# A change to a kernel

A Trainium2 kernel in raw Bass. Each change is traced through the code before it is run; then its result is given, and at the end why.

## The inputs

From the reference program:

~~~python
kernel_name = 'mk_flamingo_gated_d2_seqx_r8_f4dd32'
~~~

The reference program's inputs, by name, type and shape:

~~~text
x: float32 [4, 512, 128]
ctx_1024: float32 [4, 154, 128]
mask_BxSxS2_ik1: int32 [4, 512, 154]
g_xattn: float32 [2]
g_ffn: float32 [2]
L0_xattn_Wq: float32 [16, 128, 8]
L0_xattn_Wk: float32 [16, 128, 8]
L0_xattn_Wv: float32 [16, 128, 8]
L0_xattn_Wu: float32 [128, 128]
L0_xattn_bu: float32 [128]
L0_ffn_Wg: float32 [128, 8]
L0_ffn_W1: float32 [8, 128, 256]
L0_ffn_W2: float32 [8, 256, 128]
L1_xattn_Wq: float32 [128, 128]
L1_xattn_bq: float32 [128]
L1_xattn_Wk: float32 [128, 128]
L1_xattn_bk: float32 [128]
L1_xattn_Wv: float32 [128, 128]
L1_xattn_bv: float32 [128]
L1_xattn_Wr: float32 [128, 128]
L1_xattn_br: float32 [128]
L1_ffn_kernel: bfloat16 [128, 128]
L1_ffn_input_scale: float32 [1]
L1_ffn_kernel_scale: float32 [1]
L1_ffn_bias: bfloat16 [128]
~~~

## The kernel

This version passes the check below. Parts that the changes do not touch are left out, as marked.

~~~python
from contextlib import ExitStack
import concourse.bass as bass
from concourse import mybir
P = 128
ALU = mybir.AluOpType
ACT = mybir.ActivationFunctionType
X = mybir.AxisListType.X
F32 = mybir.dt.float32
BF16 = mybir.dt.bfloat16
F16 = mybir.dt.float16
I32 = mybir.dt.int32
U32 = mybir.dt.uint32
H, DK = 16, 8
HG = 4
NG = H // HG
ROWS = P // HG
MROW = 3 * DK
E_N, F_N = 8, 256
FC = E_N * F_N // P
WS = 64.0
MASKED = -1.0e30
EPS = 1e-5
TWO_PI = 6.283185307179586
TWO_PI_HI = 6.28125
TWO_PI_LO = TWO_PI - TWO_PI_HI
PI = 3.1415925
ROUND = 12582912.0
W_COLS = {}
# ... lines 29 to 34 left out
W_TOTAL = _at
W_EARLY = W_COLS["wg"][0]
C_COLS = {"ident": (0, 128), "lo_q": (128, 129), "lo_k": (129, 130), "one": (130, 131), "iota": (131, 139)}
C_TOTAL = 139
def flamingo_gated(nc, x, ctx_t, mask, wts, w1, w2, kern, kbias, consts, out):
    B, S, D = x.shape
    T = ctx_t.shape[2]
    ST = S // P
    T0 = P
    TR = T - T0
    TH = T // 2
# ... lines 46 to 49 left out
    with ExitStack() as stack:
        def sb(name, shape, dt):
            return stack.enter_context(nc.sbuf_tensor(name, shape, dt))
        def sem(name):
            return stack.enter_context(nc.semaphore(name))
# ... lines 55 to 85 left out
        def w(name):
            a, b = W_COLS[name]
            return w_sb[:, a:b]
        def cst(name):
            a, b = C_COLS[name]
            return c_sb[:, a:b]
# ... lines 92 to 102 left out
        bias_t = sb("bias_t", [P, 2, S], BF16)
# ... lines 104 to 114 left out
        xn0_t = sb("xn0_t", [P, S], F32)
# ... lines 116 to 138 left out
        comb_t = sb("comb_t", [P, S], F16)
# ... lines 140 to 153 left out
        fv = sb("fv", [P, ST * D], F32)
        fe = sb("fe", [P, ST * D], I32)
        fc = sb("fc", [P, ST * D], F32)
        fw = sb("fw", [P, ST * D], F32)
        fq = sb("fq", [P, ST * D], F32)
        fo = sb("fo", [P, ST * D], F32)
        fn = sb("fn", [P, ST * D], F32)
        xq = sb("xq", [P, ST, D], BF16)
        xq_t = sb("xq_t", [P, S], BF16)
        y_s = sb("y_s", [P, ST, D], BF16)
        y_sb = sb("y_sb", [P, ST, D], BF16)
        x4 = sb("x4", [P, ST, D], F32)
        ps = stack.enter_context(nc.psum_tensor("ps", [P, 8, 512], F32))
        def bank(n):
            return ps[:, n, :]
        def bank16(n, dt):
            return ps[:, n, :].bitcast(dt)
        ROWB, SCB, AVB, TRB, BA, BB = (0, 1), (2, 3), 4, 5, 6, 7
        def halves(b):
            return ps[:, b:b + 2, :].rearrange("p a (b t) -> p (a b) t", b=2)[:, :, 0:T]
        k_ps, s1_ps = halves(ROWB[0]), halves(BA)
        consts_in, early_in, late_in, ctx_all_in, w1_in, w2_in, kern_in = map(
            sem, ["consts_in", "early_in", "late_in", "ctx_all_in", "w1_in", "w2_in", "kern_in"])
        zeros_set, ones_set, gates_set, kc_mm, kc_ready, z_mm, z_reduced, khat_ready = map(
            sem, ["zeros_set", "ones_set", "gates_set", "kc_mm", "kc_ready", "z_mm", "z_reduced", "khat_ready"])
        attn_w_set, ffn_w_set, dve_setup, v1_mm, v1_ready = map(
            sem, ["attn_w_set", "ffn_w_set", "dve_setup", "v1_mm", "v1_ready"])
        x_loaded, x_res_loaded, ctx_loaded, mask_loaded, stored = map(
            sem, ["x_loaded", "x_res_loaded", "ctx_loaded", "mask_loaded", "stored"])
        dve_step, pool_step = sem("dve_step"), sem("pool_step")
        DVE_START, DVE_LOOP = 16, 32
        POOL_START, POOL_LOOP = 2, 4
        PER = {
            "ctx_rem_ready": 1, "mask_zero": 1, "bias_ready": 1, "bias_tr": 1, "bias_t_ready": 1,
            "k_mm": 1, "k_hi_ready": 1, "k_ready": 1, "v_mm": 1, "v_ready": 1,
            "var0_ready": 1, "rstd0_ready": 1, "xn0_ready": 1, "xn0_tr": 1, "xn0_t_ready": 1,
            "q_mm": NG, "q_hi_ready": NG, "q_ready": NG,
            "max_mm": 2 * NG * ST, "max_done": 2 * NG * ST, "max_tr": NG, "q_shifted": NG,
# ... lines 192 to 195 left out
            "gate_mm": 1, "gate_read": 1, "gap_ready": 1, "e_gap_ready": 1, "comb_ready": 1, "comb_tr": 1,
            "comb_t_ready": 1, "cbc_mm": E_N, "cbc_ready": E_N, "up_mm": FC, "h_ready": FC, "hc_ready": FC,
            "down_mm": FC, "ffn_t_ready": 1, "ffn_tr": 1, "x2_ready": 1,
            "var2_ready": 1, "rstd2_ready": 1, "xn2_ready": 1, "xn2_tr": 1, "xn2_t_ready": 1, "q1_mm": 1,
# ... lines 200 to 204 left out
        SEM = {name: sem(name) for name in PER}
        def at(name, b, k=None):
            return b * PER[name] + (PER[name] if k is None else k)
        rows = [("row_scores", ST * g + s) for g in range(NG) for s in range(ST)]
        for g in reversed(range(NG)):
            rows.insert(ST * g + ST + (1 if g < NG - 1 else 0), ("max_rows", g))
        prep = [("context", 0), ("bias", 0), ("norm_a", 0), ("k_blocks", 0), ("norm_b", 0), ("v_blocks", 0),
                ("bias_t", 0), ("xn0_t", 0), ("queries", 0), ("queries", 1), ("queries", 2), ("queries", 3)]
        def score_steps(g):
            return [("scores", (HG + 1) * g + j) for j in range(HG + 1)]
        attn = (score_steps(0) + score_steps(1) + [("weighted_v", 0), ("av_copy", 0)]
                + score_steps(2) + [("values_back", 0), ("weighted_v", 1), ("av_copy", 1)]
                + score_steps(3) + [("values_back", 1), ("weighted_v", 2), ("av_copy", 2), ("values_back", 2),
                                    ("weighted_v", 3), ("av_copy", 3), ("values_back", 3), ("project", 0)])
        gate = [("norm_a", 1), ("norm_b", 1), ("xn1_t", 0), ("gate", 0), ("top2", 0), ("combine", 0),
                ("comb_t", 0)] + [("spread", e) for e in range(E_N)]
        ffn = [("up", 0)] + [("ffn", f) for f in range(FC)]
        tail = [("ffn_out", 0), ("norm_a", 2), ("norm_b", 2), ("xn2_t", 0), ("q1", 0), ("s1", 0), ("p1_t", 0),
                ("o1", 0), ("norm_a", 3), ("norm_b", 3), ("quantize", 0), ("xq_t", 0), ("y1", 0)]
        BACK = gate + ffn + tail
        def merged(a, b):
            out, n = [], 0
            for k, step in enumerate(a):
                out.append(step)
                while n < len(b) and (n + 1) * len(a) <= (k + 1) * len(b):
                    out.append(b[n])
                    n += 1
            return out + b[n:]
        early_rows, late_rows = rows[:len(rows) // 2], rows[len(rows) // 2:]
        ALL = merged(gate, early_rows) + merged(ffn, late_rows) + merged(attn + prep, tail)
        prep_names, attn_names = {step for step in prep}, {step for step in rows + attn}
        def run(steps, order, b):
            for name, k in order:
                ahead = 2 if (name, k) in prep_names else 1 if (name, k) in attn_names else 0
                if name in steps and not (isinstance(b, int) and b + ahead >= B):
                    steps[name](b + ahead, k)
        def alone(eng):
            eng.wait_ge(consts_in, 16)
        block = stack.enter_context(nc.Block())
        @block.sync
        def _(sp):
            sp.dma_start(x_in[:, :, :], x_v[0, :, :, :]).then_inc(x_loaded, 16)
            sp.dma_start(w_sb[:, 0:W_EARLY], wts[:, 0:W_EARLY]).then_inc(early_in, 16)
            sp.dma_start(ctx_sb[:, :], ctx_t[0, :, :]).then_inc(ctx_loaded, 16)
            sp.dma_start(c_sb[:, :], consts[:, :]).then_inc(consts_in, 16)
            sp.dma_start(mask_sb[:, :, :], mask_v[0, :, :, :]).then_inc(mask_loaded, 16)
            sp.dma_start(w_sb[:, W_EARLY:W_TOTAL], wts[:, W_EARLY:W_TOTAL]).then_inc(late_in, 16)
            sp.dma_start(ctx_all[:, :, :], ctx_t.rearrange("b d t -> d b t")).then_inc(ctx_all_in, 16)
            sp.dma_start(w1_sb[:, :], w1[:, :]).then_inc(w1_in, 16)
            sp.dma_start(kern_sb[:, :], kern[:, :]).then_inc(kern_in, 16)
            sp.dma_start(kbias_sb[:, :], kbias[:, :]).then_inc(kern_in, 16)
            sp.dma_start(x_res[:, :, :], x_v[0, :, :, :]).then_inc(x_res_loaded, 16)
            sp.dma_start(w2_sb[:, :, :], w2.rearrange("p (c d) -> p c d", d=D)).then_inc(w2_in, 16)
            sp.sem_inc(stored, 1)
            def one(b):
                return b if isinstance(b, int) else bass.ds(b, 1)
            def tokens(v, b):
                return v[b, :, :, :] if isinstance(b, int) else v[bass.ds(b, 1), :, :, :].rearrange(
                    "a p s d -> (a p) s d")
            def load_next(b):
                sp.wait_ge(SEM["v_mm"], at("v_mm", b - 1))
                sp.dma_start(ctx_sb[:, :], ctx_t[b, :, :] if isinstance(b, int) else
                             ctx_t[bass.ds(b, 1), :, :].rearrange("a d t -> (a d) t")).then_inc(ctx_loaded, 16)
                sp.wait_ge(SEM["mask_zero"], at("mask_zero", b - 1))
                sp.dma_start(mask_sb[:, :, :], tokens(mask_v, b)).then_inc(mask_loaded, 16)
                sp.wait_ge(SEM["xn0_ready"], at("xn0_ready", b - 1))
                sp.dma_start(x_in[:, :, :], tokens(x_v, b)).then_inc(x_loaded, 16)
            def load_residual(b):
                sp.wait_ge(SEM["x1_ready"], at("x1_ready", b - 1))
                sp.dma_start(x_res[:, :, :], tokens(x_v, b)).then_inc(x_res_loaded, 16)
            def store(b):
                sp.wait_ge(SEM["x4_ready"], at("x4_ready", b))
                sp.dma_start(tokens(out_v, b), x4[:, :, :]).then_inc(stored, 16)
            load_next(1)
            load_residual(1)
            with sp.Fori(0, B - 2) as i:
                load_next(i + 2)
                store(i)
                load_residual(i + 2)
            store(B - 2)
            store(B - 1)
            sp.wait_ge(stored, 16 * B + 1)
        @block.gpsimd
        def _(pool):
            for t in (wq_rep, wk_rep, ctx_rem, kdiag, krem, neg_max, vaug, vrem, comb):
                nc.gpsimd.memset(t[:], 0.0).then_inc(zeros_set, 1)
            nc.gpsimd.memset(bias_rem[:], MASKED).then_inc(zeros_set, 1)
            nc.gpsimd.memset(half_neg[:], -0.5).then_inc(zeros_set, 1)
            nc.gpsimd.memset(eps[:], EPS).then_inc(zeros_set, 1)
            pool.wait_ge(zeros_set, 12)
            nc.gpsimd.memset(vaug[:, :, DK:DK + 1], 1.0).then_inc(ones_set, 1)
            for j in range(HG):
                pool.wait_ge(ones_set, j + 1)
                nc.gpsimd.memset(vrem[ROWS * j:ROWS * j + ROWS, :, j, DK:DK + 1], 1.0).then_inc(ones_set, 1)
            chain = [0, 0]
            def norm_a(b, n):
                pool.wait_ge(SEM[f"var{n}_ready"], at(f"var{n}_ready", b))
                chain[1] += 1
                nc.gpsimd.tensor_tensor(var_e[:, n, :], mv[:, n, :, 1], eps[:, :], ALU.add).then_inc(pool_step, 1)
                pool.wait_ge(pool_step, chain[0] + chain[1])
                nc.gpsimd.tensor_tensor(rstd[:, n, :], var_e[:, n, :], half_neg[:, :], ALU.pow
                                        ).then_inc(SEM[f"rstd{n}_ready"], 1)
            steps = {"norm_a": norm_a}
            run(steps, prep, -2)
            run(steps, prep, -1)
            assert chain[1] == POOL_START
            with pool.Fori(0, B - 2) as i:
                chain[:] = [POOL_START + i * POOL_LOOP, 0]
                run(steps, ALL, i)
            assert chain[1] == POOL_LOOP
            chain[:] = [POOL_START + (B - 2) * POOL_LOOP, 0]
            run(steps, ALL, B - 2)
            run(steps, BACK, B - 1)
        @block.scalar
        def _(act):
            def context_features():
                act.wait_ge(late_in, 16)
                act.wait_ge(kc_mm, 1)
                nc.scalar.activation(kz[:, :, :].rearrange("p (h b) t -> p h (b t)", h=2),
                                     ps[:, BA:BB + 1, 0:2 * T], ACT.Identity, bias=w("bk1")).then_inc(kc_ready, 1)
            def cosines():
                act.wait_ge(z_reduced, 1)
                nc.scalar.activation(khat[:, :, :], kz_n[:, :, :], ACT.Sin).then_inc(khat_ready, 1)
            def context(b, _):
                act.wait_ge(SEM["k_mm"], at("k_mm", b))
                nc.scalar.activation(k_hi[:, :, :], k_ps, ACT.Identity, bias=cst("one")
                                     ).then_inc(SEM["k_hi_ready"], 1)
            def copy_bias(b, _):
                act.wait_ge(SEM["bias_tr"], at("bias_tr", b))
                nc.scalar.activation(bias_t[:, :, :].rearrange("p a s -> p (a s)"), bank16(TRB, BF16), ACT.Copy
                                     ).then_inc(SEM["bias_t_ready"], 1)
            def copy_xn0(b, _):
                act.wait_ge(SEM["xn0_tr"], at("xn0_tr", b))
                nc.scalar.activation(xn0_t[:, :], bank(TRB), ACT.Copy).then_inc(SEM["xn0_t_ready"], 1)
            def queries(b, g):
                act.wait_ge(SEM["q_mm"], at("q_mm", b, g + 1))
                if g >= 2:
                    act.wait_ge(SEM["q_ready"], at("q_ready", b, g - 1))
                nc.scalar.activation(q_hi[:, g % 2, :], bank(SCB[g % 2]), ACT.Copy
                                     ).then_inc(SEM["q_hi_ready"], 1)
            def scores(b, n):
                g, j = divmod(n, HG + 1)
                act.wait_ge(SEM["score_mm"], at("score_mm", b, n + 1))
                if g >= 2 and j == 0:
                    act.wait_ge(SEM["av_mm"], at("av_mm", b, g - 1))
                nc.scalar.activation(probs_t[:, g % 2, j, :], bank(SCB[n % 2]), ACT.Exp
                                     ).then_inc(SEM["probs_ready"], 1)
            def av_copy(b, g):
                act.wait_ge(SEM["av_mm"], at("av_mm", b, g + 1))
                if g >= 2:
                    act.wait_ge(SEM["av_tr"], at("av_tr", b, g - 1))
                nc.scalar.activation(av_t[:, g % 2, :], bank(AVB), ACT.Copy).then_inc(SEM["av_ready"], 1)
            def project(b, _):
                act.wait_ge(SEM["att_tr"], at("att_tr", b))
                nc.scalar.activation(att_t[:, :], bank(TRB), ACT.Copy).then_inc(SEM["att_t_ready"], 1)
            def copy_xn1(b, _):
                act.wait_ge(SEM["xn1_tr"], at("xn1_tr", b))
                nc.scalar.activation(xn_hi[:, :], bank(BA), ACT.Copy).then_inc(SEM["xhi_ready"], 1)
            def top2(b, _):
                act.wait_ge(SEM["gap_ready"], at("gap_ready", b))
                nc.scalar.activation(e_gap[:, :], gap[:, :], ACT.Exp, scale=1.0 / WS
                                     ).then_inc(SEM["e_gap_ready"], 1)
            def comb_turn(b, _):
                act.wait_ge(SEM["comb_tr"], at("comb_tr", b))
                nc.scalar.activation(comb_t[:, :], bank16(BA, F16)[:, 0:S], ACT.Copy
                                     ).then_inc(SEM["comb_t_ready"], 1)
            def spread(b, e):
                act.wait_ge(SEM["cbc_mm"], at("cbc_mm", b, e + 1))
                nc.scalar.activation(cbc[:, e, :], bank((BB, BA)[e % 2]), ACT.Copy).then_inc(SEM["cbc_ready"], 1)
            def silu(b, f):
                act.wait_ge(SEM["up_mm"], at("up_mm", b, f + 1))
                if f >= 3:
                    act.wait_ge(SEM["hc_ready"], at("hc_ready", b, f - 2))
                nc.scalar.activation(h_sb[:, f % 3, :], bank(BA), ACT.Silu, scale=1.0 / WS
                                     ).then_inc(SEM["h_ready"], 1)
            def ffn_step(b, f):
                if f + 1 < FC:
                    silu(b, f + 1)
            def ffn_out(b, _):
                act.wait_ge(SEM["down_mm"], at("down_mm", b))
                nc.scalar.activation(ffn_t[:, :], bank(BB), ACT.Copy).then_inc(SEM["ffn_t_ready"], 1)
            def copy_xn2(b, _):
                act.wait_ge(SEM["xn2_tr"], at("xn2_tr", b))
                nc.scalar.activation(xn_t[:, :], bank(BB), ACT.Copy).then_inc(SEM["xn2_t_ready"], 1)
            def q1(b, _):
                act.wait_ge(SEM["q1_mm"], at("q1_mm", b))
                nc.scalar.activation(q1_t[:, :], bank(BA), ACT.Identity, bias=w("bq1")
                                     ).then_inc(SEM["q1_ready"], 1)
            def s1(b, _):
                act.wait_ge(SEM["nmax1_ready"], at("nmax1_ready", b))
                for s in range(ST):
                    nc.scalar.activation(p1[:, s, :], s1_ps[:, s, :], ACT.Exp, bias=nmax1[:, s:s + 1],
                                         accum_out=sum1[:, s:s + 1]).then_inc(SEM["p1_ready"], 1)
            def copy_p1(b, _):
                act.wait_ge(SEM["p1_tr"], at("p1_tr", b))
                nc.scalar.activation(p1_t[0:TH, 0, :], ps[0:TH, BA, :], ACT.Copy).then_inc(SEM["p1a_ready"], 1)
            def copy_xq(b, _):
                act.wait_ge(SEM["xq_tr"], at("xq_tr", b))
                nc.scalar.activation(xq_t[:, :], bank16(BB, BF16)[:, 0:S], ACT.Copy
                                     ).then_inc(SEM["xq_t_ready"], 1)
            def y1(b, _):
                act.wait_ge(SEM["y1_mm"], at("y1_mm", b))
                nc.scalar.activation(y_s[:, :, :].rearrange("p s d -> p (s d)"), bank(BA), ACT.Copy,
                                     scale=s_prod[:, 0:1]).then_inc(SEM["y1_ready"], 1)
            steps = {
                "context": context, "bias_t": copy_bias, "xn0_t": copy_xn0, "queries": queries, "scores": scores,
                "av_copy": av_copy, "project": project, "xn1_t": copy_xn1, "top2": top2, "comb_t": comb_turn,
                "spread": spread, "up": silu, "ffn": ffn_step, "ffn_out": ffn_out, "xn2_t": copy_xn2, "q1": q1,
                "s1": s1, "p1_t": copy_p1, "xq_t": copy_xq, "y1": y1,
            }
            act.wait_ge(early_in, 16)
            nc.scalar.activation(gates[:, :], w("g"), ACT.Tanh).then_inc(gates_set, 1)
            act.wait_ge(consts_in, 16)
            run(steps, prep, -2)
            context_features()
            cosines()
            run(steps, rows + attn, -1)
            run(steps, prep, -1)
            with act.Fori(0, B - 2) as i:
                run(steps, ALL, i)
            run(steps, ALL, B - 2)
            run(steps, BACK, B - 1)
        @block.vector
        def _(dve):
            setup = [0]
            def set_up(ins):
                setup[0] += 1
                ins.then_inc(dve_setup, 1)
                dve.wait_ge(dve_setup, setup[0])
            def round_e4m3(step, v, n, dst):
                step(nc.vector.tensor_scalar(fe[:, 0:n], v.bitcast(I32), 0x7F800000, None, ALU.bitwise_and))
                step(nc.vector.tensor_scalar(fc[:, 0:n], fe[:, 0:n].bitcast(F32), 2.0 ** -6, 1.5 * 2.0 ** 20,
                                             ALU.max, ALU.mult))
                step(nc.vector.tensor_tensor(fw[:, 0:n], v, fc[:, 0:n], ALU.add))
                step(nc.vector.tensor_tensor(fq[:, 0:n], fw[:, 0:n], fc[:, 0:n], ALU.subtract))
                step(nc.vector.tensor_tensor(fo[:, 0:n], fq[:, 0:n], fq[:, 0:n], ALU.mult))
                step(nc.vector.tensor_scalar(fn[:, 0:n], fo[:, 0:n], 448.0 ** 2, 3.0e38, ALU.is_gt, ALU.mult))
                step(nc.vector.tensor_scalar(fo[:, 0:n], fn[:, 0:n], 3.0e38, 0.0, ALU.mult, ALU.mult))
                return nc.vector.tensor_tensor(dst, fo[:, 0:n], fq[:, 0:n], ALU.add)
            scale = float(DK) ** -0.25
            dve.wait_ge(early_in, 16)
            dve.wait_ge(zeros_set, 12)
            for dst, src in ((wk_rep, "wk0"), (wq_rep, "wq0")):
                for r in range(3):
                    nc.vector.tensor_scalar(dst[:, :, DK * r:DK * r + DK],
                                            w(src).rearrange("p (h k) -> p h k", k=DK), scale, None, ALU.mult)
            dve.wait_ge(consts_in, 16)
            nc.vector.tensor_copy(ident16[:, :], ident)
            nc.vector.tensor_copy(identb[:, :], ident).then_inc(attn_w_set, 1)
            nc.vector.tensor_tensor(sel[:, :, :],
                                    ident[:, 0:E_N].unsqueeze(2).broadcast_to([P, E_N, P]),
                                    ident[:, E_N:2 * E_N].unsqueeze(2).broadcast_to([P, E_N, P]), ALU.add)
            dve.wait_ge(ones_set, HG + 1)
            def cosine_arguments():
                dve.wait_ge(late_in, 16)
                dve.wait_ge(z_mm, 1)
                zf = kz[:, :, :].rearrange("p b t -> p (b t)")
                rf = kz_n[:, :, :].rearrange("p b t -> p (b t)")
                nf = kz_k[:, :, :].rearrange("p b t -> p (b t)")
                set_up(nc.vector.tensor_scalar(kz[:, :, :].rearrange("p (h b) t -> p h (b t)", h=2),
                                               ps[:, BA:BB + 1, 0:2 * T], w("br1"), None, ALU.add))
                set_up(nc.vector.tensor_scalar(zf, zf, TWO_PI / 4, None, ALU.add))
                set_up(nc.vector.tensor_scalar(nf, zf, 1.0 / TWO_PI, ROUND, ALU.mult, ALU.add))
                set_up(nc.vector.tensor_scalar(nf, nf, ROUND, None, ALU.subtract))
                set_up(nc.vector.scalar_tensor_tensor(out=rf, in0=nf, scalar=-TWO_PI_HI, in1=zf,
                                                      op0=ALU.mult, op1=ALU.add))
                set_up(nc.vector.scalar_tensor_tensor(out=zf, in0=nf, scalar=-TWO_PI_LO, in1=rf,
                                                      op0=ALU.mult, op1=ALU.add))
                nc.vector.tensor_scalar(rf, zf, PI, -PI, ALU.min, ALU.max).then_inc(z_reduced, 1)
            def second_values():
                dve.wait_ge(v1_mm, 1)
                nc.vector.tensor_tensor(
                    v1[0:TH, :, :, :].rearrange("p b c d -> p (b c) d"),
                    ps[0:TH, BA:BB + 1, :].rearrange("p a (c d) -> p (a c) d", d=D),
                    w("bv1")[0:TH, :].unsqueeze(1).broadcast_to([TH, 2 * B, D]), ALU.add).then_inc(v1_ready, 1)
            def ffn_weights():
                set_up(nc.vector.tensor_scalar(wg_s[:, :], w("wg"), WS, None, ALU.mult))
                set_up(nc.vector.tensor_copy(wg_hi[:, :], wg_s[:, :]))
                nc.vector.tensor_tensor(wg_lo[:, :], wg_s[:, :], wg_hi[:, :], ALU.subtract)
                dve.wait_ge(w1_in, 16)
                w1_hf = w1_hi[:, :, :].rearrange("p c f -> p (c f)")
                w1_lf = w1_lo[:, :, :].rearrange("p c f -> p (c f)")
                set_up(nc.vector.tensor_scalar(w1_s[:, :], w1_sb[:, :], WS, None, ALU.mult))
                set_up(nc.vector.tensor_copy(w1_hf, w1_s[:, :]))
                nc.vector.tensor_tensor(w1_lf, w1_s[:, :], w1_hf, ALU.subtract).then_inc(ffn_w_set, 1)
                set_up(nc.vector.reciprocal(s_inv[:, :], w("s")))
                nc.vector.tensor_tensor(s_prod[:, :], w("s")[:, 0:1], w("s")[:, 1:2], ALU.mult)
                dve.wait_ge(kern_in, 32)
                set_up(nc.vector.tensor_scalar(fv[:, 0:P], kern_sb[:, :], s_inv[:, 1:2], None, ALU.mult))
                set_up(round_e4m3(set_up, fv[:, 0:P], P, kern_q[:, :]))
                dve.wait_ge(gates_set, 1)
            chain = [0, 0]
            def settled(ins):
                chain[1] += 1
                ins.then_inc(dve_step, 1)
                dve.wait_ge(dve_step, chain[0] + chain[1])
            def norm_source(n):
                return (x_in, x1, x2, x3)[n]
            def norm_a(b, n):
                if n == 0:
                    dve.wait_ge(x_loaded, b * 16 + 16)
# ... lines 506 to 514 left out
                last.then_inc(SEM[f"var{n}_ready"], 1)
            def norm_b(b, n):
                dve.wait_ge(SEM[f"rstd{n}_ready"], at(f"rstd{n}_ready", b))
                by = rstd[:, n, :]
                if n == 0:
                    settled(nc.vector.tensor_tensor(rstd_q[:, :], rstd[:, 0, :], keep[:, :], ALU.mult))
                    by = rstd_q
                dst = (xn0, xn, xn, xb)[n]
                for s in range(ST):
                    last = nc.vector.tensor_scalar(dst[:, s, :], norm_source(n)[:, s, :], mv[:, n, s, 0:1],
                                                   by[:, s:s + 1], ALU.subtract, ALU.mult)
                last.then_inc(SEM[f"xn{n}_ready"], 1)
            def context(b, _):
                dve.wait_ge(ctx_loaded, b * 16 + 16)
                nc.vector.tensor_copy(ctx_rem[:, :, 0:TR],
                                      ctx_sb[:, T0:T].unsqueeze(1).broadcast_to([P, HG, TR])
                                      ).then_inc(SEM["ctx_rem_ready"], 1)
            def mask_bias(b, _):
                dve.wait_ge(mask_loaded, b * 16 + 16)
                nc.vector.tensor_scalar(is_zero[:, :, :], mask_sb[:, :, :], 0.0, None, ALU.is_equal
                                        ).then_inc(SEM["mask_zero"], 1)
                dve.wait_ge(SEM["mask_zero"], at("mask_zero", b))
                settled(nc.vector.tensor_reduce(all_zero[:, :], is_zero[:, :, :], X, ALU.min))
                settled(nc.vector.tensor_scalar(keep[:, :], all_zero[:, :], -1.0, 1.0, ALU.mult, ALU.add))
                settled(nc.vector.tensor_scalar(fill[:, :], keep[:, :], MASKED, None, ALU.mult))
                nc.vector.tensor_tensor(bias_st[:, :, :], is_zero[:, :, :],
                                        fill[:, :].unsqueeze(2).broadcast_to([P, ST, T]), ALU.mult)
                for j in range(HG):
                    last = nc.vector.tensor_tensor(bias_rem[:, :, j, 0:TR], is_zero[:, :, T0:T],
                                                   fill[:, :].unsqueeze(2).broadcast_to([P, ST, TR]), ALU.mult)
                last.then_inc(SEM["bias_ready"], 1)
            def k_blocks(b, _):
                dve.wait_ge(SEM["k_hi_ready"], at("k_hi_ready", b))
                for j in range(HG):
                    r = slice(ROWS * j, ROWS * j + ROWS)
                    last = nc.vector.scalar_tensor_tensor(out=kdiag[r, :, j, :], in0=k_hi[r, :, :],
                                                          scalar=cst("lo_k")[r, :], in1=k_ps[r, :, :],
                                                          op0=ALU.mult, op1=ALU.add)
                settled(last)
                for j in range(HG):
                    r = slice(ROWS * j, ROWS * j + ROWS)
                    last = nc.vector.tensor_copy(krem[r, :, j, 0:TR], kdiag[r, :, j, T0:T])
                last.then_inc(SEM["k_ready"], 1)
            def v_blocks(b, _):
                dve.wait_ge(SEM["v_mm"], at("v_mm", b))
                vb = bank(SCB[0])
# ... lines 561 to 566 left out
                last.then_inc(SEM["v_ready"], 1)
            def queries(b, g):
                dve.wait_ge(SEM["q_hi_ready"], at("q_hi_ready", b, g + 1))
                nc.vector.scalar_tensor_tensor(out=qst[:, g, :], in0=q_hi[:, g % 2, :], scalar=cst("lo_q"),
                                               in1=bank(SCB[g % 2]), op0=ALU.mult, op1=ALU.add
                                               ).then_inc(SEM["q_ready"], 1)
            def row_max(b, n):
                g, s = divmod(n, ST)
                for h in range(2):
                    dve.wait_ge(SEM["max_mm"], at("max_mm", b, 2 * n + h + 1))
                    nc.vector.tensor_reduce(
                        neg_max[:, g, s, :].rearrange("p (j r) -> p j r", r=ROWS)[:, 2 * h:2 * h + 2, MROW],
                        bank(ROWB[h])[:, 0:2 * T].rearrange("p (h t) -> p h t", t=T),
                        X, ALU.max, negate=True).then_inc(SEM["max_done"], 1)
            def shift(b, g):
                dve.wait_ge(SEM["max_tr"], at("max_tr", b, g + 1))
                nc.vector.tensor_tensor(qst[:, g, :], qst[:, g, :], bank16(TRB, F16)[:, 0:S], ALU.add
                                        ).then_inc(SEM["q_shifted"], 1)
# ... lines 585 to 602 left out
            def low_part(b, _):
                dve.wait_ge(SEM["xhi_ready"], at("xhi_ready", b))
                nc.vector.tensor_tensor(xn_lo[:, :], bank(BA), xn_hi[:, :], ALU.subtract
                                        ).then_inc(SEM["xlo_ready"], 1)
            def top2(b, _):
                dve.wait_ge(SEM["gate_mm"], at("gate_mm", b))
                nc.vector.tensor_copy(logits[:, :, :], bank(BB)[:, 0:ST * E_N].rearrange("p (s e) -> p s e", e=E_N)
# ... lines 610 to 620 left out
                settled(nc.vector.tensor_copy(top_f[:, :, :], top_i[:, :, 0:2]))
            def combine(b, _):
                dve.wait_ge(SEM["e_gap_ready"], at("e_gap_ready", b))
                settled(nc.vector.tensor_scalar(gw[:, 0, :], e_gap[:, :], 1.0, None, ALU.add))
# ... lines 625 to 650 left out
            def ffn_step(b, f):
                if f + 1 < FC:
                    weigh(b, f + 1)
            def ffn_out(b, _):
                dve.wait_ge(SEM["ffn_tr"], at("ffn_tr", b))
                nc.vector.scalar_tensor_tensor(out=x2[:, :, :].rearrange("p s d -> p (s d)"), in0=bank(BA),
                                               scalar=gates[:, 1:2],
                                               in1=x1[:, :, :].rearrange("p s d -> p (s d)"),
                                               op0=ALU.mult, op1=ALU.add).then_inc(SEM["x2_ready"], 1)
            def s1(b, _):
                dve.wait_ge(SEM["s1_mm"], at("s1_mm", b))
                nc.vector.tensor_reduce(nmax1[:, :], s1_ps, X, ALU.max, negate=True
                                        ).then_inc(SEM["nmax1_ready"], 1)
            def copy_p1(b, _):
                dve.wait_ge(SEM["p1_ready"], at("p1_ready", b))
                settled(nc.vector.reciprocal(r1[:, :], sum1[:, :]))
                nc.vector.tensor_scalar(r1g[:, :], r1[:, :], gates[:, 2:3], None, ALU.mult)
                dve.wait_ge(SEM["p1_tr"], at("p1_tr", b))
                nc.vector.tensor_copy(p1_t[0:TH, 1, :], ps[0:TH, BB, :]).then_inc(SEM["p1b_ready"], 1)
# ... lines 670 to 677 left out
            def quantize(b, _):
                dve.wait_ge(SEM["xn3_ready"], at("xn3_ready", b))
                settled(nc.vector.tensor_scalar(fv[:, :], xb[:, :, :].rearrange("p s d -> p (s d)"),
                                                s_inv[:, 0:1], None, ALU.mult))
                round_e4m3(settled, fv[:, :], ST * D, xq[:, :, :].rearrange("p s d -> p (s d)")
                           ).then_inc(SEM["xq_ready"], 1)
            def y1(b, _):
                dve.wait_ge(SEM["y1_ready"], at("y1_ready", b))
                settled(nc.vector.tensor_tensor(y_sb[:, :, :], y_s[:, :, :],
                                                kbias_sb[:, :].unsqueeze(1).broadcast_to([P, ST, D]), ALU.add))
                dve.wait_ge(stored, b * 16 + 1)
                nc.vector.scalar_tensor_tensor(out=x4[:, :, :], in0=y_sb[:, :, :], scalar=gates[:, 3:4],
                                               in1=x3[:, :, :], op0=ALU.mult, op1=ALU.add
                                               ).then_inc(SEM["x4_ready"], 1)
            steps = {
                "context": context, "bias": mask_bias, "norm_a": norm_a, "norm_b": norm_b, "k_blocks": k_blocks,
                "v_blocks": v_blocks, "queries": queries, "row_scores": row_max, "max_rows": shift,
                "values_back": normalize, "project": project, "xn1_t": low_part, "top2": top2,
                "combine": combine, "up": weigh, "ffn": ffn_step, "ffn_out": ffn_out, "s1": s1, "p1_t": copy_p1,
                "o1": o1, "quantize": quantize, "y1": y1,
            }
            run(steps, prep, -2)
            cosine_arguments()
            run(steps, rows, -1)
            second_values()
            ffn_weights()
            run(steps, attn, -1)
            run(steps, prep, -1)
            assert chain[1] == DVE_START, chain[1]
            with dve.Fori(0, B - 2) as i:
                chain[:] = [DVE_START + i * DVE_LOOP, 0]
                run(steps, ALL, i)
            assert chain[1] == DVE_LOOP, chain[1]
            chain[:] = [DVE_START + (B - 2) * DVE_LOOP, 0]
            run(steps, ALL, B - 2)
            run(steps, BACK, B - 1)
        @block.tensor
        def _(pe):
            def transposes(dst, src, idn):
                for s in range(ST):
                    last = nc.tensor.transpose(dst[:, P * s:P * s + P], src[:, s, :], idn)
                return last
            def context_features():
                pe.wait_ge(late_in, 16)
                pe.wait_ge(ctx_all_in, 16)
                for h in range(2):
                    last = nc.tensor.matmul(ps[:, BA + h, 0:2 * T], w("wk1"),
                                            ctx_all[:, 2 * h:2 * h + 2, :].rearrange("p b t -> p (b t)"),
                                            start=True, stop=True)
                last.then_inc(kc_mm, 1)
            def context_projections():
                pe.wait_ge(kc_ready, 1)
                for h in range(2):
                    last = nc.tensor.matmul(ps[:, BA + h, 0:2 * T], w("wr1"),
                                            kz[:, 2 * h:2 * h + 2, :].rearrange("p b t -> p (b t)"),
                                            start=True, stop=True)
                last.then_inc(z_mm, 1)
            def second_values():
                pe.wait_ge(z_reduced, 1)
                for b in range(B):
                    for c in range(2):
                        o = ps[0:TH, BA + b // 2, D * (2 * (b % 2) + c):D * (2 * (b % 2) + c + 1)]
                        last = nc.tensor.matmul(o, ctx_all[:, b, TH * c:TH * c + TH], w("wv1"),
                                                start=True, stop=True)
                last.then_inc(v1_mm, 1)
            def context(b, _):
                pe.wait_ge(ctx_loaded, b * 16 + 16)
                for g in range(NG):
# ... lines 746 to 753 left out
            def turn_bias(b, _):
                pe.wait_ge(SEM["bias_ready"], at("bias_ready", b))
                t = bank16(TRB, BF16)
                transposes(t[:, 0:S], bias_st[:, :, 0:T0], identb[:, :])
                transposes(t[:, S:2 * S], bias_rem[:, :, :, :].rearrange("p s j r -> p s (j r)"), identb[:, :]
                           ).then_inc(SEM["bias_tr"], 1)
            def turn_xn0(b, _):
                pe.wait_ge(SEM["xn0_ready"], at("xn0_ready", b))
                pe.wait_ge(SEM["bias_t_ready"], at("bias_t_ready", b))
                transposes(bank(TRB), xn0, ident).then_inc(SEM["xn0_tr"], 1)
            def queries(b, g):
                if g == 0:
                    pe.wait_ge(SEM["xn0_t_ready"], at("xn0_t_ready", b))
# ... lines 767 to 769 left out
                nc.tensor.matmul(bank(SCB[g % 2]), wq_rep[:, HG * g:HG * g + HG, :].rearrange("p h r -> p (h r)"),
                                 xn0_t[:, :], start=True, stop=True).then_inc(SEM["q_mm"], 1)
            def row_scores(b, n):
                g, s = divmod(n, ST)
                if s == 0:
# ... lines 775 to 777 left out
                for h in range(2):
# ... lines 779 to 784 left out
                    nc.tensor.matmul(o.rearrange("p (h t) -> p h t", h=2), identb[:, :],
                                     bias_st[:, s, :].unsqueeze(1).broadcast_to([P, 2, T]),
                                     start=False, stop=True).then_inc(SEM["max_mm"], 1)
            def max_rows(b, g):
                pe.wait_ge(SEM["max_done"], at("max_done", b, 2 * ST * (g + 1)))
                if g >= 1:
                    pe.wait_ge(SEM["q_shifted"], at("q_shifted", b, g))
                transposes(bank16(TRB, F16)[:, 0:S], neg_max[:, g, :, :], ident16[:, :]
                           ).then_inc(SEM["max_tr"], 1)
# ... lines 794 to 831 left out
            def turn_xn1(b, _):
                pe.wait_ge(SEM["xn1_ready"], at("xn1_ready", b))
                transposes(bank(BA), xn, ident).then_inc(SEM["xn1_tr"], 1)
# ... lines 835 to 843 left out
            def comb_turn(b, _):
                pe.wait_ge(SEM["comb_ready"], at("comb_ready", b))
                transposes(bank16(BA, F16)[:, 0:S], comb, ident16[:, :]).then_inc(SEM["comb_tr"], 1)
            def spread(b, e):
                if e == 0:
                    pe.wait_ge(SEM["comb_t_ready"], at("comb_t_ready", b))
                if e >= 2:
                    pe.wait_ge(SEM["cbc_ready"], at("cbc_ready", b, e - 1))
                nc.tensor.matmul(bank((BB, BA)[e % 2]), sel[:, e, :], comb_t[:, :], start=True, stop=True
                                 ).then_inc(SEM["cbc_mm"], 1)
# ... lines 854 to 862 left out
            def ffn_step(b, f):
                if f + 1 < FC:
                    up(b, f + 1)
                pe.wait_ge(SEM["hc_ready"], at("hc_ready", b, f + 1))
                nc.tensor.matmul(bank(BB), w2_sb[:, f, :], hc_sb[:, f % 3, :], start=(f == 0),
                                 stop=(f == FC - 1)).then_inc(SEM["down_mm"], 1)
            def ffn_out(b, _):
                pe.wait_ge(SEM["ffn_t_ready"], at("ffn_t_ready", b))
                transposes(bank(BA), ffn_t[:, :].rearrange("p (s q) -> p s q", q=P), ident
                           ).then_inc(SEM["ffn_tr"], 1)
            def turn_xn2(b, _):
                pe.wait_ge(SEM["xn2_ready"], at("xn2_ready", b))
                transposes(bank(BB), xn, ident).then_inc(SEM["xn2_tr"], 1)
            def q1(b, _):
                pe.wait_ge(SEM["xn2_t_ready"], at("xn2_t_ready", b))
                nc.tensor.matmul(bank(BA), w("wq1"), xn_t[:, :], start=True, stop=True
                                 ).then_inc(SEM["q1_mm"], 1)
            def s1(b, _):
                pe.wait_ge(SEM["q1_ready"], at("q1_ready", b))
                for s in range(ST):
                    keys = khat[:, b, :] if isinstance(b, int) else khat[:, bass.ds(b, 1), :].rearrange(
                        "p b t -> p (b t)")
                    last = nc.tensor.matmul(s1_ps[:, s, :], q1_t[:, P * s:P * s + P], keys, start=True, stop=True)
                last.then_inc(SEM["s1_mm"], 1)
# ... lines 887 to 903 left out
            def turn_xq(b, _):
                pe.wait_ge(SEM["xq_ready"], at("xq_ready", b))
                transposes(bank16(BB, BF16)[:, 0:S], xq, identb[:, :]).then_inc(SEM["xq_tr"], 1)
            def y1(b, _):
                pe.wait_ge(SEM["xq_t_ready"], at("xq_t_ready", b))
                for s in range(ST):
                    last = nc.tensor.matmul(bank(BA)[:, D * s:D * s + D], xq_t[:, P * s:P * s + P], kern_q[:, :],
                                            start=True, stop=True)
                last.then_inc(SEM["y1_mm"], 1)
            steps = {
                "context": context, "bias_t": turn_bias, "xn0_t": turn_xn0, "queries": queries,
                "row_scores": row_scores, "max_rows": max_rows, "scores": scores, "weighted_v": weighted_v,
                "values_back": values_back, "project": project, "xn1_t": turn_xn1, "gate": gate_logits,
                "comb_t": comb_turn, "spread": spread, "up": up, "ffn": ffn_step, "ffn_out": ffn_out,
                "xn2_t": turn_xn2, "q1": q1, "s1": s1, "p1_t": turn_p1, "o1": o1, "xq_t": turn_xq, "y1": y1,
            }
            pe.wait_ge(attn_w_set, 1)
            run(steps, prep, -2)
            context_features()
            context_projections()
            run(steps, rows, -1)
            second_values()
            run(steps, attn, -1)
            run(steps, prep, -1)
            pe.wait_ge(v1_ready, 1)
            pe.wait_ge(ffn_w_set, 1)
            pe.wait_ge(w2_in, 16)
            pe.wait_ge(khat_ready, 1)
            with pe.Fori(0, B - 2) as i:
                run(steps, ALL, i)
            run(steps, ALL, B - 2)
            run(steps, BACK, B - 1)
def kernel(**inputs):
    import numpy as _np
    import concourse.bacc as _bacc
    from concourse import mybir as _mybir
    from concourse.bass_utils import run_bass_kernel_spmd as _run
    a = {n: _np.asarray(v) for n, v in inputs.items()}
    def rows(v):
        return _np.broadcast_to(v.reshape(1, -1), (P, v.size))
    def heads(v):
        return v.transpose(1, 0, 2).reshape(P, P)
    parts = {
        "wq0": heads(a["L0_xattn_Wq"]), "wk0": heads(a["L0_xattn_Wk"]), "wv0": heads(a["L0_xattn_Wv"]),
        "wu0": a["L0_xattn_Wu"], "bu0": rows(a["L0_xattn_bu"]),
        "g": rows(_np.stack([a["g_xattn"], a["g_ffn"]], 1)),
        "s": rows(_np.concatenate([a["L1_ffn_input_scale"], a["L1_ffn_kernel_scale"]])),
        "wg": a["L0_ffn_Wg"], "wq1": a["L1_xattn_Wq"], "wk1": a["L1_xattn_Wk"], "wv1": a["L1_xattn_Wv"],
        "wr1": a["L1_xattn_Wr"], "bq1": a["L1_xattn_bq"].reshape(P, 1), "bk1": a["L1_xattn_bk"].reshape(P, 1),
        "br1": a["L1_xattn_br"].reshape(P, 1), "bv1": rows(a["L1_xattn_bv"]),
    }
    wts = _np.concatenate([parts[n] for n in W_COLS], 1)
    row = _np.arange(P) % ROWS
    part = row // DK
    consts = _np.zeros((P, C_TOTAL), _np.float32)
    consts[:, 0:P] = _np.eye(P)
    consts[:, C_COLS["lo_q"][0]] = -(part == 1).astype(_np.float32)
    consts[:, C_COLS["lo_k"][0]] = (row == MROW).astype(_np.float32) - (part == 2)
    consts[:, C_COLS["one"][0]] = row == MROW
    consts[:, slice(*C_COLS["iota"])] = _np.arange(E_N)
    arrays = {
        "x": a["x"],
        "ctx_t": a["ctx_1024"].transpose(0, 2, 1),
        "mask": a["mask_BxSxS2_ik1"],
        "wts": wts,
        "w1": a["L0_ffn_W1"].transpose(1, 0, 2).reshape(P, -1),
        "w2": a["L0_ffn_W2"].reshape(FC, P, P).transpose(1, 0, 2).reshape(P, -1),
        "kern": a["L1_ffn_kernel"],
        "kbias": rows(a["L1_ffn_bias"]),
        "consts": consts,
    }
    arrays = {n: _np.ascontiguousarray(v) for n, v in arrays.items()}
    nc = _bacc.Bacc("TRN2", target_bir_lowering=False, num_devices=1)
    args = [nc.dram_tensor(n, v.shape, _mybir.dt.from_np(v.dtype), kind="ExternalInput").ap()
            for n, v in arrays.items()]
    out = nc.dram_tensor("out", a["x"].shape, F32, kind="ExternalOutput").ap()
    flamingo_gated(nc, *args, out)
    return _run(nc, [arrays], core_ids=[0]).results[0]["out"]
~~~

## The check

Each version is built for the chip and then run in the instruction-level simulator with its race detector on. The run must end, and the outputs must be finite and agree with the reference within bounds. A version can fail by a data race, a semaphore race, a deadlock, NaN or inf, wrong values, a read of memory that it has not written, or a refusal by the build. The simulator fills memory that was never written with NaN and refuses most reads of bytes that still belong to an earlier tile.

## Change 1, to the kernel above

~~~diff
--- before.py
+++ after.py
@@ -157,7 +157,6 @@
         fw = sb("fw", [P, ST * D], F32)
         fq = sb("fq", [P, ST * D], F32)
         fo = sb("fo", [P, ST * D], F32)
-        fn = sb("fn", [P, ST * D], F32)
         xq = sb("xq", [P, ST, D], BF16)
         xq_t = sb("xq_t", [P, S], BF16)
         y_s = sb("y_s", [P, ST, D], BF16)
@@ -181,8 +180,9 @@
         x_loaded, x_res_loaded, ctx_loaded, mask_loaded, stored = map(
             sem, ["x_loaded", "x_res_loaded", "ctx_loaded", "mask_loaded", "stored"])
         dve_step, pool_step = sem("dve_step"), sem("pool_step")
-        DVE_START, DVE_LOOP = 16, 32
-        POOL_START, POOL_LOOP = 2, 4
+        DVE_START, DVE_LOOP = 17, 30
+        POOL_START, POOL_LOOP = 3, 4
+        ROWS_EARLY = 10
         PER = {
             "ctx_rem_ready": 1, "mask_zero": 1, "bias_ready": 1, "bias_tr": 1, "bias_t_ready": 1,
             "k_mm": 1, "k_hi_ready": 1, "k_ready": 1, "v_mm": 1, "v_ready": 1,
@@ -208,35 +208,33 @@
         rows = [("row_scores", ST * g + s) for g in range(NG) for s in range(ST)]
         for g in reversed(range(NG)):
             rows.insert(ST * g + ST + (1 if g < NG - 1 else 0), ("max_rows", g))
-        prep = [("context", 0), ("bias", 0), ("norm_a", 0), ("k_blocks", 0), ("norm_b", 0), ("v_blocks", 0),
-                ("bias_t", 0), ("xn0_t", 0), ("queries", 0), ("queries", 1), ("queries", 2), ("queries", 3)]
+        prep_norm = [("mask", 0), ("norm_a", 0), ("norm_b", 0)]
+        prep_kv = [("context", 0), ("bias", 0), ("k_blocks", 0), ("v_blocks", 0), ("bias_t", 0)]
+        prep_q = [("xn0_t", 0), ("queries", 0), ("queries", 1), ("queries", 2), ("queries", 3)]
+        prep = prep_norm + prep_kv + prep_q
         def score_steps(g):
             return [("scores", (HG + 1) * g + j) for j in range(HG + 1)]
         attn = (score_steps(0) + score_steps(1) + [("weighted_v", 0), ("av_copy", 0)]
                 + score_steps(2) + [("values_back", 0), ("weighted_v", 1), ("av_copy", 1)]
                 + score_steps(3) + [("values_back", 1), ("weighted_v", 2), ("av_copy", 2), ("values_back", 2),
                                     ("weighted_v", 3), ("av_copy", 3), ("values_back", 3), ("project", 0)])
-        gate = [("norm_a", 1), ("norm_b", 1), ("xn1_t", 0), ("gate", 0), ("top2", 0), ("combine", 0),
-                ("comb_t", 0)] + [("spread", e) for e in range(E_N)]
+        norm1 = [("norm_a", 1), ("norm_b", 1), ("xn1_t", 0)]
+        gate = [("gate", 0), ("top2", 0), ("combine", 0), ("comb_t", 0)] + [("spread", e) for e in range(E_N)]
         ffn = [("up", 0)] + [("ffn", f) for f in range(FC)]
         tail = [("ffn_out", 0), ("norm_a", 2), ("norm_b", 2), ("xn2_t", 0), ("q1", 0), ("s1", 0), ("p1_t", 0),
                 ("o1", 0), ("norm_a", 3), ("norm_b", 3), ("quantize", 0), ("xq_t", 0), ("y1", 0)]
-        BACK = gate + ffn + tail
-        def merged(a, b):
-            out, n = [], 0
-            for k, step in enumerate(a):
-                out.append(step)
-                while n < len(b) and (n + 1) * len(a) <= (k + 1) * len(b):
-                    out.append(b[n])
-                    n += 1
-            return out + b[n:]
-        early_rows, late_rows = rows[:len(rows) // 2], rows[len(rows) // 2:]
-        ALL = merged(gate, early_rows) + merged(ffn, late_rows) + merged(attn + prep, tail)
-        prep_names, attn_names = {step for step in prep}, {step for step in rows + attn}
+        def woven(*chains):
+            placed = [(start + (end - start) * k / len(steps), n, k, step)
+                      for n, (steps, start, end) in enumerate(chains) for k, step in enumerate(steps)]
+            return [step for _, _, _, step in sorted(placed)]
+        GATING = woven((gate, 0, 12), (rows[:ROWS_EARLY], 0, 12))
+        EXPERTS = woven((ffn, 0, 30), (rows[ROWS_EARLY:], 0, 20), (prep_norm, 20, 30))
+        ATTENTION = woven((tail, 0, 32), (attn, 0, 32), (norm1, 32, 38), (prep_kv + prep_q, 31, 38))
+        LOOP = GATING + EXPERTS + ATTENTION
         def run(steps, order, b):
             for name, k in order:
-                ahead = 2 if (name, k) in prep_names else 1 if (name, k) in attn_names else 0
-                if name in steps and not (isinstance(b, int) and b + ahead >= B):
+                ahead = 2 if (name, k) in prep else 1 if (name, k) in rows + attn + norm1 else 0
+                if name in steps and not (isinstance(b, int) and not 0 <= b + ahead < B):
                     steps[name](b + ahead, k)
         def alone(eng):
             eng.wait_ge(consts_in, 16)
@@ -306,15 +304,15 @@
                                         ).then_inc(SEM[f"rstd{n}_ready"], 1)
             steps = {"norm_a": norm_a}
             run(steps, prep, -2)
-            run(steps, prep, -1)
+            run(steps, LOOP, -1)
             assert chain[1] == POOL_START
             with pool.Fori(0, B - 2) as i:
                 chain[:] = [POOL_START + i * POOL_LOOP, 0]
-                run(steps, ALL, i)
+                run(steps, LOOP, i)
             assert chain[1] == POOL_LOOP
             chain[:] = [POOL_START + (B - 2) * POOL_LOOP, 0]
-            run(steps, ALL, B - 2)
-            run(steps, BACK, B - 1)
+            run(steps, LOOP, B - 2)
+            run(steps, LOOP, B - 1)
         @block.scalar
         def _(act):
             def context_features():
@@ -418,12 +416,11 @@
             run(steps, prep, -2)
             context_features()
             cosines()
-            run(steps, rows + attn, -1)
-            run(steps, prep, -1)
+            run(steps, LOOP, -1)
             with act.Fori(0, B - 2) as i:
-                run(steps, ALL, i)
-            run(steps, ALL, B - 2)
-            run(steps, BACK, B - 1)
+                run(steps, LOOP, i)
+            run(steps, LOOP, B - 2)
+            run(steps, LOOP, B - 1)
         @block.vector
         def _(dve):
             setup = [0]
@@ -437,9 +434,7 @@
                                              ALU.max, ALU.mult))
                 step(nc.vector.tensor_tensor(fw[:, 0:n], v, fc[:, 0:n], ALU.add))
                 step(nc.vector.tensor_tensor(fq[:, 0:n], fw[:, 0:n], fc[:, 0:n], ALU.subtract))
-                step(nc.vector.tensor_tensor(fo[:, 0:n], fq[:, 0:n], fq[:, 0:n], ALU.mult))
-                step(nc.vector.tensor_scalar(fn[:, 0:n], fo[:, 0:n], 448.0 ** 2, 3.0e38, ALU.is_gt, ALU.mult))
-                step(nc.vector.tensor_scalar(fo[:, 0:n], fn[:, 0:n], 3.0e38, 0.0, ALU.mult, ALU.mult))
+                step(nc.vector.tensor_scalar(fo[:, 0:n], fq[:, 0:n], 7.2e35, 0.0, ALU.mult, ALU.mult))
                 return nc.vector.tensor_tensor(dst, fo[:, 0:n], fq[:, 0:n], ALU.add)
             scale = float(DK) ** -0.25
             dve.wait_ge(early_in, 16)
@@ -529,7 +524,7 @@
                 nc.vector.tensor_copy(ctx_rem[:, :, 0:TR],
                                       ctx_sb[:, T0:T].unsqueeze(1).broadcast_to([P, HG, TR])
                                       ).then_inc(SEM["ctx_rem_ready"], 1)
-            def mask_bias(b, _):
+            def mask_rows(b, _):
                 dve.wait_ge(mask_loaded, b * 16 + 16)
                 nc.vector.tensor_scalar(is_zero[:, :, :], mask_sb[:, :, :], 0.0, None, ALU.is_equal
                                         ).then_inc(SEM["mask_zero"], 1)
@@ -537,6 +532,7 @@
                 settled(nc.vector.tensor_reduce(all_zero[:, :], is_zero[:, :, :], X, ALU.min))
                 settled(nc.vector.tensor_scalar(keep[:, :], all_zero[:, :], -1.0, 1.0, ALU.mult, ALU.add))
                 settled(nc.vector.tensor_scalar(fill[:, :], keep[:, :], MASKED, None, ALU.mult))
+            def mask_bias(b, _):
                 nc.vector.tensor_tensor(bias_st[:, :, :], is_zero[:, :, :],
                                         fill[:, :].unsqueeze(2).broadcast_to([P, ST, T]), ALU.mult)
                 for j in range(HG):
@@ -690,27 +686,26 @@
                                                in1=x3[:, :, :], op0=ALU.mult, op1=ALU.add
                                                ).then_inc(SEM["x4_ready"], 1)
             steps = {
-                "context": context, "bias": mask_bias, "norm_a": norm_a, "norm_b": norm_b, "k_blocks": k_blocks,
-                "v_blocks": v_blocks, "queries": queries, "row_scores": row_max, "max_rows": shift,
+                "context": context, "mask": mask_rows, "bias": mask_bias, "norm_a": norm_a, "norm_b": norm_b,
+                "k_blocks": k_blocks, "v_blocks": v_blocks, "queries": queries, "row_scores": row_max, "max_rows": shift,
                 "values_back": normalize, "project": project, "xn1_t": low_part, "top2": top2,
                 "combine": combine, "up": weigh, "ffn": ffn_step, "ffn_out": ffn_out, "s1": s1, "p1_t": copy_p1,
                 "o1": o1, "quantize": quantize, "y1": y1,
             }
             run(steps, prep, -2)
             cosine_arguments()
-            run(steps, rows, -1)
+            run(steps, GATING + EXPERTS, -1)
             second_values()
             ffn_weights()
-            run(steps, attn, -1)
-            run(steps, prep, -1)
+            run(steps, ATTENTION, -1)
             assert chain[1] == DVE_START, chain[1]
             with dve.Fori(0, B - 2) as i:
                 chain[:] = [DVE_START + i * DVE_LOOP, 0]
-                run(steps, ALL, i)
+                run(steps, LOOP, i)
             assert chain[1] == DVE_LOOP, chain[1]
             chain[:] = [DVE_START + (B - 2) * DVE_LOOP, 0]
-            run(steps, ALL, B - 2)
-            run(steps, BACK, B - 1)
+            run(steps, LOOP, B - 2)
+            run(steps, LOOP, B - 1)
         @block.tensor
         def _(pe):
             def transposes(dst, src, idn):
@@ -921,18 +916,17 @@
             run(steps, prep, -2)
             context_features()
             context_projections()
-            run(steps, rows, -1)
+            run(steps, GATING + EXPERTS, -1)
             second_values()
-            run(steps, attn, -1)
-            run(steps, prep, -1)
+            run(steps, ATTENTION, -1)
             pe.wait_ge(v1_ready, 1)
             pe.wait_ge(ffn_w_set, 1)
             pe.wait_ge(w2_in, 16)
             pe.wait_ge(khat_ready, 1)
             with pe.Fori(0, B - 2) as i:
-                run(steps, ALL, i)
-            run(steps, ALL, B - 2)
-            run(steps, BACK, B - 1)
+                run(steps, LOOP, i)
+            run(steps, LOOP, B - 2)
+            run(steps, LOOP, B - 1)
 def kernel(**inputs):
     import numpy as _np
     import concourse.bacc as _bacc
~~~

### Trace

1. The hunks in order.
 - `fn` (SBUF, fp32) is deleted.
 - `DVE_START, DVE_LOOP` go from 16, 32 to 17, 30; `POOL_START` goes from 2 to 3; `ROWS_EARLY = 10` is new.
 - `prep` is reordered into `prep_norm`, `prep_kv`, `prep_q`; `norm1` leaves `gate`; `woven` replaces `merged`; `run` also skips negative batches and moves `norm1` one batch ahead.
 - Pool, scalar, vector and tensor streams run `LOOP` for -1, i, B-2, B-1.
 - `round_e4m3` replaces three steps by one on `fo`.
 - `mask_bias` splits into `mask_rows` and `mask_bias`.
 - Vector and tensor startup place `second_values` between `GATING + EXPERTS` and `ATTENTION`.

2. Does the new rounding step give the same values? `fo = fq * 7.2e35 * 0.0`. At |fq| = 448 the product is 3.2256e38, under 3.4028e38, so `fo` is ±0. The next grid value is 480: 3.456e38 overflows, and inf times 0 is NaN. The old steps also gave NaN above 448. `fq` is settled before the read and `fo` before the add. No printed line uses `fn` any more. The arithmetic is equivalent.

3. Step counts. `quantize` had 1 + 7 settled instructions and now has 1 + 5, so 32 - 2 = 30. The mask split keeps three settled calls. Startup now covers prep(0), rows and attn(0), prep(1) and norm1(0). That adds `norm_a(0,1)`; `norm_b` settles only for n = 0. 17 requires one settled call in `norm_a`, whose lines are partly left out. Pool: norm_a(0,0), norm_a(1,0), norm_a(0,1) are 3, and each trip has four. The constants agree as far as printed.

4. Batches. B is 4 from the two pairs of `ctx_all`; ST is 4 from the one-bank `bank(BA)` holding ST*D, and FC is 16. `run(LOOP, -1)` gives ahead-0 steps b = -1 (skipped), ahead-1 steps b = 0, ahead-2 steps b = 1. Trips i = 0, 1 give i, i+1, i+2. At B-2 the ahead-2 steps reach 4 and are skipped; at B-1 only ahead-0 steps remain. Every batch gets each step once. Splitting the -1 pass on vector and tensor retains the list order; scalar has no ahead step in `GATING` or `EXPERTS`.

5. Order inside `ATTENTION`. Tail: 13 steps in 0 to 32, with y1 at 29.5. Attn: 33 steps, values_back(3) at 30.06 and project at 31.03. Prep: ten distinct printed entries at spacing 7/13 once `prep_kv + prep_q` is counted as 5 + 5; the next step fixes the spacing. norm1: 32, 34, 36.

6. Correction: `prep_kv + prep_q` has ten steps, so spacing is 0.7: context 31, bias 31.7, k_blocks 32.4, v_blocks 33.1, bias_t 33.8, xn0_t 34.5, queries from 35.2. Thus context(b+2) now precedes project(b+1), while all others follow it.

7. Does that swap corrupt a bank? Context fills `k_ps` (banks 0, 1), and `v_blocks` reads bank 2. Project's transposed input is in TRB, read by scalar `project`. Its output bank and part of tensor `context` are left out. On the printed part, turn_bias overwrites TRB only after `bias_ready`, which vector raises after its project step. Nothing printed shows an overlap; this is residual uncertainty.

8. Does early norm1 break bank BA? `turn_xn1(b+1)` writes BA after y1(b)'s matmuls, and scalar still has to read BA for `y_s`. Tensor waits only for `xn1_ready(b+1)`. Vector raises it from norm_b, after vector y1(b), which waits `y1_ready(b)`. The scalar read has therefore completed. This closes.

9. The same question at startup: `v1` is read by vector from BA and BB, while tensor waits `v1_ready` only after `ATTENTION`. `xn1_ready(0)` is raised by vector after `second_values` and after several `set_up` waits in `ffn_weights`. The Trainium skill's page "TensorE: Matmul & The Clock Gate" states that the Vector queue is strict FIFO, and those later self-waits stand between the read and the signal. Closed.

10. Buffers of norm1. `xn` for batch b was read by `turn_xn2(b)`; vector has since waited `s1_mm(b)`, downstream of that transpose, before norm_b(b+1, 1). `xn_hi` is overwritten by scalar after `xn1_tr(b+1)`, behind all up matmuls of b on tensor. `xn_lo` follows `xhi_ready`. Next, comb_turn(b+1) overwrites BA after `comb_ready`, and vector's low_part read came earlier. The intervening prep prints only banks 0 to 4. `x1(b)` is read by ffn_out(b) at the head of the tail, ahead of project(b+1). `mv` and `rstd` slot 1 are handed over by `var1_ready` and `rstd1_ready`.

11. Buffers of the early `prep_norm`, at 20 to 30 of `EXPERTS`. `is_zero`, `fill`, `keep` for b+1 were used by bias and norm_b in the preceding trip on vector itself; `fill` is settled before `mask_bias`. `xn0(b+1)` was read by turn_xn0(b+1); vector waited `q_hi_ready(b+1)`, which depends on it. `xn0_t(b+1)` is overwritten only in the next prep. Closed on printed readers.

12. `xn0_ready` used to imply k_blocks and bias were done. Who relied on it? turn_bias waits `bias_ready`; turn_xn0 waits `bias_t_ready`; SP uses it for `x_in`, read by norm_a and norm_b only. v_blocks was already after norm_b, so it was never implied. row_scores' waits are left out, but vector's queries still follow k_blocks. `bias_st` and `bias_rem` are overwritten after project(b+1), whose inputs come from completed scores.

13. Can the early mask wait stall? mask(b+2) in trip b needs SP's load_next(b+2). That needs `v_mm(b+1)`, `mask_zero(b+1)`, `xn0_ready(b+1)` and, before it in SP order, x4_ready(b-1) and x1_ready(b), all from trip b-1. For trip 0, load_residual(1) needs x1_ready(0) from the -1 pass; mask(1) needs only load_next(1). y1(b) waits store(b-1), already reachable. No cycle.

14. Weights for early steps: turn_xn1(0) needs `ident`, which vector read after `consts_in` before `attn_w_set`. gate(0) remains behind `ffn_w_set`. `gates_set` is waited in `ffn_weights`, before project(0). Pool's order of norms follows the same list as vector's.

15. No fault follows from the printed lines. The riskiest moved access is `transposes(bank(BA), xn, ident)`, still behind y1 of the preceding batch; vector's `dve.wait_ge(SEM["y1_ready"], ...)` ahead of `xn1_ready` closes it. The context and project swap is the main remaining doubt. The forecast is a pass.

Verdict before the run: it passes the check (chance of passing: 83 in 100).

### Result

The version passed the check.

## Why change 1 passed

A near version deadlocked:

~~~text
DeadlockException: Deadlock detected!
simulate(): machine quiescent with 40 timeline(s) still parked — deadlock:
  core 0 I-1089: parked on SemWait { wait: SyncWait { sync_type: semaphore, id: 143, ant_name: Some("q_hi_ready"), wait_mode: sem_ge_imm, wait_value: Some(5), wait_reg: None }, receive_overhead_ns: 7 }
  core 0 I-159: parked on SemWait { wait: SyncWait { sync_type: semaphore, id: 137, ant_name: Some("var0_ready"), wait_mode: sem_ge_reg, wait_value: None, wait_reg: Some("Pool_tmp_156") }, receive_overhead_ns: 35 }
[cut]
~~~

From that version to this one:

~~~diff
--- before.py
+++ after.py
@@ -230,5 +230,5 @@
         GATING = woven((gate, 0, 12), (rows[:ROWS_EARLY], 0, 12))
         EXPERTS = woven((ffn, 0, 30), (rows[ROWS_EARLY:], 0, 20), (prep_norm, 20, 30))
-        ATTENTION = woven((tail, 0, 32), (attn, 0, 32), (norm1, 32, 38), (prep_kv, 31, 34), (prep_q, 33, 38))
+        ATTENTION = woven((tail, 0, 32), (attn, 0, 32), (norm1, 32, 38), (prep_kv + prep_q, 31, 38))
         LOOP = GATING + EXPERTS + ATTENTION
         def run(steps, order, b):
~~~

The easiest place to break is the order of two prep steps on the tensor queue. `turn_xn0` executes `pe.wait_ge(SEM["bias_t_ready"], ...)`. That semaphore comes from scalar `copy_bias`, which waits `bias_tr` from tensor `turn_bias`. So `("bias_t", 0)` must precede `("xn0_t", 0)` in the list.

Here one chain, `(prep_kv + prep_q, 31, 38)`, has ten steps at spacing 0.7: `bias_t` falls at 33.8 and `xn0_t` at 34.5. A single chain in `woven` cannot reverse its own steps.

The near version used `(prep_kv, 31, 34), (prep_q, 33, 38)`. The spacings are 0.6 and 1.0, so `bias_t` fell at 33.4 and `xn0_t` at 33. Tensor then waited for a bias copy whose transpose stood behind it in its own stream. Scalar, also taking `xn0_t` first, waited `xn0_tr`.

The message fits. `q_hi_ready` at 5 is `at("q_hi_ready", 1, 1)` = 4 + 1, likely vector's `queries(1, 0)` in the -1 pass. The `var0_ready` wait with a `Pool_tmp_156` register is likely Pool in its loop, starved by vector. Both are downstream; the tensor wait is not in the printed part. The initial `run(steps, prep, -2)` was safe because the plain list keeps `bias_t` first.

The rule comes from the code: an in-order stream cannot wait for what it issues later.

The trace in hindsight. The forecast was right. Steps 8 and 9 carried its main argument, on bank BA. Step 6 computed 33.8 and 34.5 and step 12 cited the `bias_t_ready` wait, but the two were never joined, so the place where the near version failed was not tested as a cycle.

Step 5 is false at "spacing 7/13": ten steps over 7 give 0.7, as step 6 corrected. Step 10 is false at "prints only banks 0 to 4": `TRB` is 5, and the printed prep steps use banks 0 to 3 and 5; BA is 6, so its conclusion stands.

Steps 3, 7, 10 and 12 rested partly on left-out lines. The pass settles, for the simulator, step 3's counts and step 7's doubt about context ahead of project. The chip was not run.

To carry over. When a reordering weaves step lists into in-order engine streams by position, compute the positions and check that every step waiting on another engine comes after the same-stream step that feeds that engine. Splitting one chain into overlapping ranges can reverse such a pair.
